# A change to a kernel

A Trainium2 kernel in raw Bass. Each change is traced through the code before it is run; then its result is given, and at the end why.

## The inputs

From the reference program:

~~~python
kernel_name = 'mk_flamingo_gated_d2_seqx_r8_1630c6'
~~~

The reference program's inputs, by name, type and shape:

~~~text
x: float32 [32, 64, 512]
ctx_4096: float32 [32, 64, 512]
g_xattn: float32 [2]
g_ffn: float32 [2]
L0_xattn_Wq: float32 [512, 512]
L0_xattn_bq: float32 [512]
L0_xattn_Wk: float32 [512, 128]
L0_xattn_bk: float32 [128]
L0_xattn_Wv: float32 [512, 128]
L0_xattn_bv: float32 [128]
L0_xattn_Wo: float32 [512, 512]
L0_xattn_bo: float32 [512]
L0_ffn_gate_w: float32 [16, 512]
L0_ffn_bias: float32 [16]
L0_ffn_Wg: float32 [16, 256, 512]
L0_ffn_Wu: float32 [16, 256, 512]
L0_ffn_Wd: float32 [16, 512, 256]
L0_ffn_Sg: float32 [256, 512]
L0_ffn_Su: float32 [256, 512]
L0_ffn_Sd: float32 [512, 256]
L1_xattn_conv_w: float32 [1, 2, 7]
L1_xattn_bn_gamma: float32 [1]
L1_xattn_bn_beta: float32 [1]
L1_ffn_Wb: float32 [512, 512]
L1_ffn_bias: float32 [512]
L1_ffn_Wr: float32 [8, 512]
L1_ffn_A: float32 [8, 16, 512]
L1_ffn_Bm: float32 [8, 512, 16]
~~~

## The kernel

This version passes the check below. Parts that the changes do not touch are left out, as marked.

~~~python
from contextlib import ExitStack
import concourse.bass as bass
from concourse import mybir
F32 = mybir.dt.float32
F32R = mybir.dt.float32r
I32 = mybir.dt.int32
ALU = mybir.AluOpType
ACT = mybir.ActivationFunctionType
AX = mybir.AxisListType.X
P = 128
B, S, D = 32, 64, 512
T = B * S
NT = T // P
KD = D // P
NKV, NG, HD = 8, 4, 16
E, I, TOPK = 16, 256, 4
WGU = KD * 2 * I
WALL = WGU + (I // P) * D
NU = T * TOPK // P + E
NSEL = 38
NSUB = S - NSEL
# ... lines 22 to 25 left out
BIG = 3.0e38
C_GATE, C_RB, C_CONV, C_BN, C_BQ, C_BK, C_BV = 0, 4, 20, 34, 36, 40, 41
C_ALL = 42
def holds(n, least):
    return n >= least if isinstance(n, int) else True
def below(n, limit):
    return n < limit if isinstance(n, int) else True
def block_program(nc, io, stop):
    (x_in, ctxT_in, cst_in, wq_in, wkv_in, wo_in, bo_in, gate_in, wall_in,
     wb_in, aw_in, bm_in, b1_in, out) = io
    with ExitStack() as ctx:
        def sb(name, shape, dt=F32, stack=ctx):
            return stack.enter_context(nc.sbuf_tensor(name, shape, dt))
        def sem(name):
            return ctx.enter_context(nc.semaphore(name))
        bank = [ctx.enter_context(nc.psum_tensor(f"bank{i}", [P, 512], F32)) for i in range(8)]
        X = sb("X", [P, NT, D])
        ctxT = sb("ctxT", [P, KD, T])
        cst = sb("cst", [P, C_ALL])
        tg = sb("tg", [P, 4])
        eps = sb("eps", [P, 1])
        ident = sb("ident", [P, P])
        stats = sb("stats", [P, NT, 6])
        mu = sb("mu", [P, NT])
        va = sb("va", [P, NT])
        dm = sb("dm", [P, NT])
        sd = sb("sd", [P, NT])
        rs = sb("rs", [P, NT])
        nb = sb("nb", [P, NT])
        xn = [sb(f"xn{j}", [P, D]) for j in range(2)]
        neg = sb("neg", [P, 8, S])
        best = sb("best", [P, 8, 8])
        band = sb("band", [P, 2, 384])
        with ExitStack() as s1:
            sb("wraw_kept", [P, WALL], F32, s1)
# ... lines 61 to 84 stand in the diff
            sc = sb("sc", [P, NT, 24], F32, sr)
            scr = sb("scr", [P, NT, 24], F32, sr)
            v8 = sb("v8", [P, NT, 8], F32, sr)
            wsum = sb("wsum", [P, NT], F32, sr)
# ... lines 89 to 95 stand in the diff
            ucnt = sb("ucnt", [P, E], I32, sr)
            ushf = sb("ushf", [P, E], I32, sr)
            unum = sb("unum", [P, E], F32, sr)
            uend = sb("uend", [P, E], F32, sr)
            ubase = sb("ubase", [P, E], F32, sr)
            ones16 = sb("ones16", [P, E], F32, sr)
            uiota = sb("uiota", [1, NU], F32, sr)
            ueid = sb("ueid", [1, NU + 1], F32, sr)
            lower = sb("lower", [P, P], F32, sr)
            onesm = sb("onesm", [P, P], F32, sr)
        with ExitStack() as s2:
            wraw = sb("wraw", [P, 2, WALL], F32, s2)
            wh = sb("wh", [P, 3, WALL], F32R, s2)
            wl = sb("wl", [P, 3, WALL], F32R, s2)
            gw = sb("gw", [P, KD, E], F32, s2)
            gwh = sb("gwh", [P, KD, E], F32R, s2)
            gwl = sb("gwl", [P, KD, E], F32R, s2)
            xh = [sb(f"xh{j}", [P, KD, P], F32R, s2) for j in range(2)]
            xl = [sb(f"xl{j}", [P, KD, P], F32R, s2) for j in range(2)]
            sg = [sb(f"sg{j}", [P, I], F32, s2) for j in range(2)]
            zz = [sb(f"zz{j}", [P, I], F32, s2) for j in range(2)]
            zh = [sb(f"zh{j}", [P, 2, P], F32R, s2) for j in range(2)]
            zl = [sb(f"zl{j}", [P, 2, P], F32R, s2) for j in range(2)]
            yo = [sb(f"yo{j}", [P, D], F32, s2) for j in range(2)]
# ... lines 120 to 126 left out
            zero = sb("zero", [P, D], F32, s2)
# ... lines 128 to 133 left out
        with ExitStack() as s3:
# ... lines 135 to 137 left out
            maps = sb("maps", [P, 2, KD, 2, B], F32, s3)
            bsel = sb("bsel", [P, 2], F32, s3)
            tot = sb("tot", [P, KD, B], F32, s3)
            ones3 = sb("ones3", [P, P], F32, s3)
            zc = sb("zc", [P, 2, KD, B], F32, s3)
            zq = sb("zq", [P, 2, KD, B], F32, s3)
# ... lines 144 to 147 left out
            amap = sb("amap", [P, 2, KD, B], F32, s3)
            asel = [sb(f"asel{j}", [P, KD, P], F32, s3) for j in range(2)]
            wb = sb("wb", [P, KD, D], F32, s3)
            aw = sb("aw", [P, KD, 136], F32, s3)
            bm = sb("bm", [P, D], F32, s3)
            b1 = sb("b1", [P, D], F32, s3)
            wbs = [sb(f"wbs{i}", [P, KD, D], F32R, s3) for i in range(2)]
            aws = [sb(f"aws{i}", [P, KD, 136], F32R, s3) for i in range(2)]
            bms = [sb(f"bms{i}", [P, D], F32R, s3) for i in range(2)]
            fh = [sb(f"fh{j}", [P, KD, P], F32R, s3) for j in range(2)]
            fl = [sb(f"fl{j}", [P, KD, P], F32R, s3) for j in range(2)]
            pr = [sb(f"pr{j}", [P, 16], F32, s3) for j in range(2)]
            prr = [sb(f"prr{j}", [P, 16], F32, s3) for j in range(2)]
            m8 = [sb(f"m8{j}", [P, 8], F32, s3) for j in range(2)]
            nm = [sb(f"nm{j}", [P, 8], F32, s3) for j in range(2)]
            lw = [sb(f"lw{j}", [P, LE], F32, s3) for j in range(2)]
            hw = [sb(f"hw{j}", [P, P], F32, s3) for j in range(2)]
            hth = [sb(f"hth{j}", [P, P], F32R, s3) for j in range(2)]
            htl = [sb(f"htl{j}", [P, P], F32R, s3) for j in range(2)]
            fo = [sb(f"fo{j}", [P, D], F32, s3) for j in range(2)]
        xn_d = nc.dram_tensor("xn_d", (T + P, D), F32, kind="Internal").ap()
        acc_d = nc.dram_tensor("acc_d", (T + P, D), F32, kind="Internal").ap()
        tab_d = nc.dram_tensor("tab_d", (NU * P, 2), I32, kind="Internal").ap()
# ... lines 171 to 177 stand in the diff
            rsig rstep rmm tables scat tab0 ids_in pad_in
            g_in0 g_in1 gid aid u_tx u_hi u_lo u_gu u_sg u_z u_zt u_zh u_zl u_y u_yo add_out0 add_out1
            tstep xload nb_ready y3a w4_hi cpre tot_ps tot_sb
            l3 t_done x3_done d3 c3 m3 r3 mstep carried sel_ready utab sum_step bn_step bn_mm bn_act cstep y3p y3 y3t x3_sum
            konst3 w4_split l4 f_tx f_hi f_lo f_h f_base f_step f_exp f_hw f_ht f_hth f_htl f_out f_fin out_d0 out_d1 x4b""".split()
        sm = {n: sem(n) for n in names}
        block = ctx.enter_context(nc.Block())
        def carry(eng):
            eng.sem_inc(sm["carried"], 1)
        def split3(eng, dst, a, b, k_list, first, last):
            n, m = 0, 3 * len(k_list)
            for k in k_list:
                for ia, ib in ((0, 0), (0, 1), (1, 0)):
                    ins = eng.matmul(dst, a[ia](k), b[ib](k), start=(first and n == 0), stop=(last and n == m - 1),
                                     skip_group_check=True)
                    n += 1
            return ins
        @block.sync
        def _(sp):
            sp.dma_start(cst[:], cst_in).then_inc(sm["cst_in"], 16)
            x_v = x_in.rearrange("(t p) d -> p t d", p=P)
            c_v = ctxT_in.rearrange("(k p) n -> p k n", p=P)
            sp.dma_start(wkv[:].rearrange("p k g m -> p k (g m)"), wkv_in.rearrange("(k p) n -> p k n", p=P)).then_inc(sm["wkv_in"], 16)
            sp.dma_start(ctxT[:, :, 0:512], c_v[:, :, 0:512]).then_inc(sm["ctx_in"], 16)
            sp.dma_start(X[:, 0:4, :], x_v[:, 0:4, :]).then_inc(sm["x_in"], 16)
            sp.dma_start(wq[:].rearrange("p k g m -> p k (g m)"), wq_in.rearrange("(k p) n -> p k n", p=P)).then_inc(sm["watt_in"], 16)
# ... lines 204 to 209 left out
            sp.wait_ge(sm["watt_in"], 16)
            sp.dma_start(wo[:], wo_in.rearrange("g p n -> p g n")).then_inc(sm["watt_in"], 16)
            sp.dma_start(bo[:], bo_in).then_inc(sm["watt_in"], 16)
# ... lines 213 to 288 left out
                sp.wait_ge(sm[f"out_d{j}"], 16 * (NT // 2))
        @block.gpsimd
        def _(pool):
            kc = [0]
            def k0(ins):
                kc[0] += 1
                ins.then_inc(sm["konst"], 1)
                pool.wait_ge(sm["konst"], kc[0])
            k0(pool.memset(ident[:], 0.0))
            k0(pool.memset(eps[:], EPS))
            k0(pool.memset(wide[:], 0.0))
            k0(pool.affine_select(wide[:], wide[:], [[-1, 390]], ALU.not_equal, 1.0, base=P + 3, channel_multiplier=1))
            k0(pool.memset(hmask[:], 1.0))
            for j in range(2):
                k0(pool.memset(vblk[j][:], 0.0))
            k0(pool.affine_select(ident[:], ident[:], [[-1, P]], ALU.not_equal, 1.0, base=0, channel_multiplier=1))
            k0(pool.affine_select(hmask[:], hmask[:], [[-HD, NKV]], ALU.is_ge, 0.0, base=0, channel_multiplier=1))
            for j in range(2):
                k0(pool.memset(vblk[j][0:S, :, 32:33], 1.0))
                k0(pool.memset(vblk[j][S:P, :, 33:34], 1.0))
            k0(pool.affine_select(hmask[:], hmask[:], [[HD, NKV]], ALU.is_ge, 0.0, base=HD - 1, channel_multiplier=-1))
# ... lines 310 to 326 stand in the diff
            for b in range(2):
                prepare(b, b)
            add_bias(0)
            with pool.Fori(1, B // 2) as h:
                for j in range(2):
                    prepare(2 * h + j, j)
                add_bias(h)
            if stop == 1:
                return
            pool.wait_ge(sm["x1_done"], NT)
            k0(pool.memset(zero[:], 0.0))
            k0(pool.memset(ids[:], 0))
            k0(pool.iota(ids[:, :, 0], [[0, NU]], base=T, channel_multiplier=1))
            k0(pool.memset(lower[:], 1.0))
            k0(pool.memset(onesm[:], 1.0))
            k0(pool.memset(ones16[:], 1.0))
            k0(pool.iota(tok[:], [[P, NT]], base=0, channel_multiplier=1))
            k0(pool.iota(uiota[:], [[1, NU]], base=0, channel_multiplier=0, allow_small_or_imprecise_dtypes=True))
            k0(pool.memset(sc[:, :, E:24], -BIG))
            k0(pool.affine_select(lower[:], lower[:], [[1, P]], ALU.is_gt, 0.0, base=0, channel_multiplier=-1))
            pool.dma_start(tab_d.rearrange("(p u) o -> p (u o)", p=P), ids[:].rearrange("p u o -> p (u o)"))\
# ... lines 348 to 351 left out
            pool.tensor_tensor(wl[:, 2, :], wraw[:, 0], wh[:, 2, :].bitcast(F32), ALU.subtract).then_inc(sm["s_split"], 1)
# ... lines 353 to 363 left out
            def gather(n, j):
# ... lines 365 to 371 left out
                carry(pool)
                pool.indirect_dma_start(xn[j][:], None, xn_d, bass.IndirectOffsetOnAxis(ap=gidx[j][:, 0:1], axis=0))\
                    .then_inc(sm[f"g_in{j}"], 16)
            def add_results(n, j):
# ... lines 376 to 382 left out
                carry(pool)
# ... lines 384 to 400 left out
            def k3(ins, wait=True):
                kd[0] += 1
                ins.then_inc(sm["konst3"], 1)
# ... lines 404 to 406 left out
            k3(pool.affine_select(bsel[:], bsel[:], [[-S, 2]], ALU.is_ge, 0.0, base=0, channel_multiplier=1))
            k3(pool.affine_select(bsel[:], bsel[:], [[S, 2]], ALU.is_ge, 0.0, base=S - 1, channel_multiplier=-1))
            k3(pool.memset(pr[0][:], -1.0))
            k3(pool.memset(pr[1][:], -1.0))
            def rest(t, j):
# ... lines 412 to 414 left out
                pool.tensor_tensor(sf[j][:], x3T[:, :, bass.ds(t * P, P)], cf[j][:], ALU.subtract).then_inc(sm["d3"], 1)
# ... lines 416 to 420 left out
            for n, (raw, parts) in enumerate(((wb, wbs), (aw, aws), (bm, bms))):
                pool.wait_ge(sm["w4_hi"], n + 1)
                pool.tensor_tensor(parts[1][:], raw[:], parts[0][:].bitcast(F32), ALU.subtract).then_inc(sm["w4_split"], 1)
            k3(pool.tensor_scalar(b1[:], b1[:], tg[:, 3:4], None, ALU.mult))
            def blend(h):
                t = 2 * h
                mk = ctxT[:, :, bass.ds(t * P, P)].rearrange("p k (b c) -> p k b c", c=S)
                av = asel[0][:].rearrange("p k (b c) -> p k b c", c=S)
                if holds(t, 2):
                    pool.wait_ge(sm["y3"], t - 1)
                pool.tensor_tensor(av, mk, amap[:, 1, :, bass.ds(2 * t, 2)].unsqueeze(3).broadcast_to([P, KD, 2, S]),
                                   ALU.mult).then_inc(sm["y3p"], 1)
                pool.wait_ge(sm["y3p"], t + 1)
                pool.tensor_tensor(av, av, amap[:, 0, :, bass.ds(2 * t, 2)].unsqueeze(3).broadcast_to([P, KD, 2, S]),
# ... lines 435 to 441 left out
            def add_bias4(t):
                pool.wait_ge(sm["l4"], t + 1)
                pool.tensor_tensor(X[:, bass.ds(t, 1), :], X[:, bass.ds(t, 1), :], b1[:].unsqueeze(1), ALU.add)\
# ... lines 445 to 448 left out
        def _(act):
# ... lines 450 to 456 left out
            def proj_out(s, r):
                act.wait_ge(sm["proj_done"], 6 * s + r + 1)
                cols = bass.ds(s * 512, 512)
                dst, at, scale = ((KT[:, cols], C_BK, 1.0), (VT[:, cols], C_BV, 1.0))[r] if r < 2 else \
                    (QT[:, r - 2, cols], C_BQ + r - 2, 0.25)
                act.activation(dst, bank[r % 2][:], ACT.Identity, bias=cst[:, at:at + 1], scale=scale)\
                    .then_inc(sm["proj_out"], 1)
            def stage1a(s):
# ... lines 465 to 470 left out
                for i in range(4):
# ... lines 472 to 475 left out
                    act.copy(xnT[:, :, i * P:(i + 1) * P],
# ... lines 477 to 481 left out
                stage1a(s)
            def exps(u, j):
                act.wait_ge(sm["dif_ready"], u + 1)
                if holds(u, 2):
                    act.wait_ge(sm["pt_done"], u - 1)
                act.activation(prob[j][:], dif[j][:].rearrange("p h k -> p (h k)"), ACT.Exp).then_inc(sm["exp_done"], 1)
            def prob_out(u, j):
                act.wait_ge(sm["pt_done"], u + 1)
                if holds(u, 2):
                    act.wait_ge(sm["pv_done"], u - 1)
                act.copy(probT[j][:].rearrange("p a q -> p (a q)"), bank[2 + j][:]).then_inc(sm["ptc_done"], 1)
            def v_out(b, j):
                act.wait_ge(sm["v_done"], b + 1)
                if holds(b, 2):
                    act.wait_ge(sm["pv_done"], 2 * b - 2)
                v = bank[5][:, 0:P].rearrange("p (a h d) -> p a h d", a=4, h=2)
                act.copy(vblk[j][0:S, :, 0:HD], v[0:S, :, 0, :]).then_inc(sm["v_ready"], 1)
                act.copy(vblk[j][S:P, :, HD:2 * HD], v[S:P, :, 1, :]).then_inc(sm["v_ready"], 1)
            def yT_out(u, i):
                act.wait_ge(sm["yt_done"], u + 1)
# ... lines 502 to 508 stand in the diff
                if below(u, 2 * B - 1):
                    exps(u + 1, (i + 1) % 2)
                if below(u, 2 * B):
                    prob_out(u, i % 2)
                if i % 2 == 1 and below(u, 2 * B - 1):
                    v_out((u + 1) // 2, (i + 1) // 2 % 2)
                if holds(u, 2) and below(u, 2 * B + 2):
                    yT_out(u - 2, (i - 2) % 4)
            v_out(0, 0)
            exps(0, 0)
            for i in range(4):
                att_act(i, i)
            with act.Fori(1, NT - 1) as t:
                for i in range(4):
                    att_act(4 * t + i, i)
            for u in range(2 * B - 4, 2 * B + 2):
                att_act(u, u % 4)
            if stop == 1:
                return
            def hi(p, n, j):
# ... lines 529 to 531 left out
                act.copy(xh[j][:].rearrange("p k n -> p (k n)"), bank[j][:]).then_inc(sm[p + "hi"], 1)
# ... lines 533 to 537 left out
            def z_hi(p, n, j):
# ... lines 539 to 541 left out
                act.copy(zh[j][:].rearrange("p k n -> p (k n)"), bank[4][:, 0:I]).then_inc(sm[p + "zh"], 1)
            def logits_out(n, j):
# ... lines 544 to 546 left out
                act.copy(lgT[j][:], bank[4 + j][0:E, 0:P]).then_inc(sm["a_rtc"], 1)
# ... lines 548 to 556 left out
            act.copy(wh[:, 2, :], wraw[:, 0]).then_inc(sm["s_hi"], 1)
# ... lines 558 to 561 left out
            def r_hi(n, j):
# ... lines 563 to 565 left out
                act.copy(xh[j][:].rearrange("p k n -> p (k n)"), bank[j][:]).then_inc(sm["r_hi"], 1)
# ... lines 567 to 577 left out
            def hi_parts(f):
                act.wait_ge(sm["wraw_in"], 16 * f + 32)
                for half in range(2):
                    cols = slice(half * WALL // 2, (half + 1) * WALL // 2)
                    act.copy(wh[:, bass.ds(f % 3, 1), cols].rearrange("p a n -> p (a n)"),
# ... lines 583 to 636 left out
            def x3_out(t, j):
                act.wait_ge(sm["t_done"], t + 1)
                act.copy(x3T[:, :, bass.ds(t * P, P)], bank[j][:].rearrange("p (k n) -> p k n", k=KD))\
                    .then_inc(sm["x3_done"], 1)
                act.wait_ge(sm["tot_ps"], t + 1)
                act.copy(tot[:, :, bass.ds(2 * t, 2)], bank[6 + j][:, 0:8].rearrange("p (k b) -> p k b", k=KD))\
# ... lines 643 to 657 left out
            for raw, parts in ((wb, wbs), (aw, aws), (bm, bms)):
                act.copy(parts[0][:], raw[:]).then_inc(sm["w4_hi"], 1)
# ... lines 660 to 663 left out
            def blend_odd(h):
# ... lines 665 to 667 left out
                for k in range(KD):
                    for b in range(2):
                        ins = act.activation(asel[1][:, k, b * S:(b + 1) * S],
                                             ctxT[:, k, bass.ds(t * P + b * S, S)], ACT.Identity,
                                             bias=amap[:, 0, k, bass.ds(2 * t + b, 1)],
                                             scale=amap[:, 1, k, bass.ds(2 * t + b, 1)])
                ins.then_inc(sm["y3a"], 1)
# ... lines 675 to 681 left out
            def f_hi(n, j):
# ... lines 683 to 685 left out
                act.copy(fh[j][:].rearrange("p k n -> p (k n)"), bank[j][:]).then_inc(sm["f_hi"], 1)
# ... lines 687 to 690 left out
            def f_hth(n, j):
# ... lines 692 to 694 left out
                act.copy(hth[j][:], bank[6][:, 0:P]).then_inc(sm["f_hth"], 1)
# ... lines 696 to 711 left out
        def _(dve):
# ... lines 713 to 715 left out
            def ln_scale(lo, n, tiles, count):
# ... lines 717 to 719 left out
                for n_, ins in enumerate((
                        lambda: dve.tensor_tensor(mu[:, at], m_e, m_o, ALU.add),
                        lambda: dve.tensor_scalar(mu[:, at], mu[:, at], 0.5, None, ALU.mult),
                        lambda: dve.tensor_tensor(dm[:, at], m_e, m_o, ALU.subtract),
                        lambda: dve.tensor_tensor(dm[:, at], dm[:, at], dm[:, at], ALU.mult),
                        lambda: dve.tensor_tensor(va[:, at], v_e, v_o, ALU.add),
                        lambda: dve.tensor_scalar(va[:, at], va[:, at], 1.0 / D, None, ALU.mult),
                        lambda: dve.scalar_tensor_tensor(va[:, at], dm[:, at], 0.25, va[:, at], ALU.mult, ALU.add))):
                    ins().then_inc(sm["lnvar"], 1)
# ... lines 729 to 732 left out
            def ln_apply(t, j, done):
                return dve.tensor_scalar(xn[j][:], X[:, bass.ds(t, 1), :].rearrange("p a d -> p (a d)"),
                                         mu[:, bass.ds(t, 1)],
                                         rs[:, bass.ds(t, 1)], ALU.subtract, ALU.mult).then_inc(sm[done], 1)
            cc = [0]
            def c(ins):
                cc[0] += 1
                ins.then_inc(sm["cstep"], 1)
# ... lines 741 to 751 left out
            dve.tensor_scalar(cst[:, C_BQ:C_BQ + NG], cst[:, C_BQ:C_BQ + NG], 0.25, None, ALU.mult).then_inc(sm["sum_step"], 1)
# ... lines 753 to 762 left out
            def choose(g, k, blk, rnd):
# ... lines 764 to 766 left out
                src = src.rearrange("p (b c) -> p b c", c=S)
                if rnd == 0:
# ... lines 769 to 772 left out
                    carry(dve)
                for b in range(8):
                    ins = dve.max(best[:, b, :], neg[:, b, :])
                ins.then_inc(sm["tstep"], 1)
                dve.wait_ge(sm["tstep"], c0 + 1)
                if rnd < 3:
                    carry(dve)
                if rnd == 3:
# ... lines 781 to 783 left out
                    carry(dve)
                for b in range(8):
                    ins = dve.match_replace(neg[:, b, :], best[:, b, :], neg[:, b, :], -BIG)
                ins.then_inc(sm["tstep"], 1)
                dve.wait_ge(sm["tstep"], c0 + 2)
                if rnd < 3:
                    carry(dve)
# ... lines 791 to 793 left out
            with dve.Fori(1, 4) as s:
                stage1a(s)
                dve.wait_ge(sm["proj_done"], 6 * s)
                for rnd in range(4):
                    choose(s - 1, 0, s - 1, rnd)
            def shift(u, j):
                dve.wait_ge(sm["s_ready"], u + 1)
                sc_v = bank[j][:].rearrange("p (h k) -> p h k", h=NKV)
                dve.tensor_reduce(mx[j][:], sc_v, AX, ALU.max).then_inc(sm["mx_ready"], 1)
                dve.wait_ge(sm["mx_ready"], u + 1)
                if holds(u, 2):
                    dve.wait_ge(sm["exp_done"], u - 1)
                dve.tensor_tensor(dif[j][:], sc_v, mx[j][:].unsqueeze(2).broadcast_to([P, NKV, S]), ALU.subtract)\
                    .then_inc(sm["dif_ready"], 1)
            def normalise(u, j):
                dve.wait_ge(sm["pv_done"], u + 1)
                o = bank[6][:, 0:136].rearrange("p (a n) -> p a n", a=4)
                dve.reciprocal(rec[j][:], o[:, :, 32:34]).then_inc(sm["rec_ready"], 1)
                dve.wait_ge(sm["rec_ready"], u + 1)
                if holds(u, 2):
                    dve.wait_ge(sm["yt_done"], u - 1)
# ... lines 815 to 820 stand in the diff
                dve.scalar_tensor_tensor(X[:, bass.ds(t, 1), :].rearrange("p a d -> p (a d)"), bank[4][:], tg[:, 0:1],
                                         X[:, bass.ds(t, 1), :].rearrange("p a d -> p (a d)"), ALU.mult, ALU.add)\
                    .then_inc(sm["x1_done"], 1)
                dve.wait_ge(sm["x1_done"], t + 1)
                ln_stats(t)
            def att_dve(u, i):
                if below(u, 2 * B - 1):
# ... lines 828 to 833 stand in the diff
            shift(0, 0)
            for i in range(4):
                att_dve(i, i)
            with dve.Fori(1, NT - 1) as t:
                for i in range(4):
# ... lines 839 to 847 stand in the diff
                return
            dve.wait_ge(sm["x1_done"], NT)
            ln_scale(0, NT, 2 * NT, 5)
            for n, (o, i) in enumerate(((gwh, gw), (gwl, gw))):
                dve.wait_ge(sm["gw_in"], 16)
                if n == 0:
                    dve.tensor_copy(gwh[:], gw[:]).then_inc(sm["sum_step"], 1)
                    dve.wait_ge(sm["sum_step"], 2)
                else:
                    dve.tensor_tensor(gwl[:], gw[:], gwh[:].bitcast(F32), ALU.subtract).then_inc(sm["sum_step"], 1)
            def x2n(n, j):
                if holds(n, 2):
                    dve.wait_ge(sm["r_tx"], n - 1)
                    dve.wait_ge(sm[f"store_in{j}"], 16 * (n // 2))
                ln_apply(n, j, "n2")
            def lo(p, n, j):
                dve.wait_ge(sm[p + "hi"], n + 1)
                dve.tensor_tensor(xl[j][:].rearrange("p k n -> p (k n)"), bank[j][:],
                                  xh[j][:].rearrange("p k n -> p (k n)").bitcast(F32), ALU.subtract)\
                    .then_inc(sm[p + "lo"], 1)
            def z_lo(p, n, j):
                dve.wait_ge(sm[p + "zh"], n + 1)
                dve.tensor_tensor(zl[j][:].rearrange("p k n -> p (k n)"), bank[4][:, 0:I],
                                  zh[j][:].rearrange("p k n -> p (k n)").bitcast(F32), ALU.subtract)\
# ... lines 872 to 886 left out
            def r_lo(n, j):
                dve.wait_ge(sm["r_hi"], n + 1)
                dve.tensor_tensor(xl[j][:].rearrange("p k n -> p (k n)"), bank[j][:],
                                  xh[j][:].rearrange("p k n -> p (k n)").bitcast(F32), ALU.subtract)\
# ... lines 891 to 899 left out
            for n in range(NT - 2, NT):
                route_dve(n, n % 2)
            rc = [0]
            def r(ins, wait=True):
                rc[0] += 1
                ins.then_inc(sm["rstep"], 1)
                if wait:
                    dve.wait_ge(sm["rstep"], rc[0])
            dve.wait_ge(sm["rsig"], 1)
            dve.wait_ge(sm["konst"], KONST2)
            rb = cst[:, C_RB:C_RB + E].unsqueeze(1).broadcast_to([P, NT, E])
            r(dve.tensor_tensor(sc[:, :, 0:E], sc[:, :, 0:E], rb, ALU.add))
            for t in range(NT):
                r(dve.max(v8[:, t, :], sc[:, t, 0:E]), t == NT - 1)
            r(dve.tensor_reduce(wsum[:], v8[:, :, 0:TOPK], AX, ALU.add))
            r(dve.tensor_scalar(wsum[:], wsum[:], 1e-20, None, ALU.add))
            r(dve.reciprocal(wrec[:], wsum[:]))
            r(dve.tensor_scalar(wrec[:], wrec[:], tg[:, 2:3], None, ALU.mult))
            r(dve.memset(v8[:, :, TOPK:8], -BIG))
            for t in range(NT):
                r(dve.match_replace(scr[:, t, :], v8[:, t, :], sc[:, t, :], BIG), t == NT - 1)
# ... lines 921 to 935 stand in the diff
            r(dve.tensor_tensor_scan(uend[:], ones16[:], unum[:], 0.0, ALU.mult, ALU.add))
            r(dve.tensor_tensor(ubase[:], uend[:], unum[:], ALU.subtract))
            r(dve.tensor_scalar(ubase[:], ubase[:], float(P), 1.0, ALU.mult, ALU.add))
            r(dve.tensor_tensor(slot[:], bank[7][:, 0:NT * E].rearrange("p (t e) -> p t e", e=E),
                                pre[:, :, 0:NT].rearrange("p e t -> p t e"), ALU.add))
            r(dve.tensor_tensor(slot[:], slot[:], ubase[:].unsqueeze(1).broadcast_to([P, NT, E]), ALU.add))
            r(dve.tensor_tensor(slot[:], slot[:], sel[:], ALU.mult))
            for t in range(NT):
                r(dve.max(k8[:, t, :], slot[:, t, :]), t == NT - 1)
            r(dve.tensor_scalar(sidx[:], k8[:, :, 0:TOPK], -1.0, None, ALU.add))
            for k in range(TOPK):
                r(dve.tensor_tensor(eq[:], slot[:], k8[:, :, k:k + 1].broadcast_to([P, NT, E]), ALU.is_equal))
                r(dve.tensor_tensor(eq[:], eq[:], sc[:, :, 0:E], ALU.mult))
                r(dve.tensor_reduce(wk[:, :, k], eq[:], AX, ALU.add))
            r(dve.tensor_tensor(wk[:], wk[:], wrec[:].unsqueeze(2).broadcast_to([P, NT, TOPK]), ALU.mult))
            r(dve.tensor_scalar(tix[:], sidx[:], P - 1, None, ALU.bitwise_and))
            r(dve.tensor_scalar(tiy[:], sidx[:], 7, None, ALU.arith_shift_right))
            r(dve.scalar_tensor_tensor(tix[:], tix[:], float(NU), tiy[:], ALU.mult, ALU.add))
            r(dve.tensor_copy(tw[:, :, :, 0], tok[:].unsqueeze(2).broadcast_to([P, NT, TOPK])))
            r(dve.tensor_copy(tw[:, :, :, 1].bitcast(F32), wk[:]))
            dve.sem_inc(sm["tables"], 1)
            def lo_parts(f):
                for half in range(2):
# ... lines 959 to 961 left out
                    ins = dve.tensor_tensor(wl[:, three, cols].rearrange("p a n -> p (a n)"),
                                            wraw[:, two, cols].rearrange("p a n -> p (a n)"),
                                            wh[:, three, cols].rearrange("p a n -> p (a n)").bitcast(F32), ALU.subtract)
                ins.then_inc(sm["w_split"], 1)
            def unit_tables():
                r(dve.tensor_tensor(ule[:], uend[0:1, :].unsqueeze(1).broadcast_to([1, NU, E]),
                                    uiota[:].unsqueeze(2).broadcast_to([1, NU, E]), ALU.is_le))
# ... lines 969 to 1039 left out
            def features_rest(t, j):
                dve.wait_ge(sm["d3"], t + 1)
                dve.tensor_reduce(maps[:, 0, :, 1, bass.ds(2 * t, 2)], sf[j][:].rearrange("p k (b c) -> p k b c", c=S),
                                  AX, ALU.max).then_inc(sm["m3"], 1)
            def features(t, j):
# ... lines 1045 to 1051 left out
                cv = cf[j][:].rearrange("p k (b c) -> p k b c", c=S)
# ... lines 1053 to 1068 left out
            c(dve.tensor_tensor(maps[:, 1, :, 1, :], tot[:], maps[:, 1, :, 0, :], ALU.subtract))
# ... lines 1070 to 1072 left out
            def b_(ins):
                bc[0] += 1
                ins.then_inc(sm["bn_step"], 1)
                dve.wait_ge(sm["bn_step"], bc[0])
            dve.wait_ge(sm["bn_mm"], 1)
            b_(dve.tensor_copy(zc[:], bank[4][:, 0:2 * KD * B].rearrange("p (k r b) -> p r k b", k=KD, r=2)))
            b_(dve.tensor_reduce(part[:], zc[:].rearrange("p r k b -> p r (k b)"), AX, ALU.add))
            dve.wait_ge(sm["bn_mm"], 2)
            b_(dve.tensor_scalar(mean[:], bank[5][:, 0:2], 1.0 / (B * D), None, ALU.mult))
            for rr in range(2):
                b_(dve.tensor_scalar(zc[:, rr], zc[:, rr], mean[:, rr:rr + 1], None, ALU.subtract))
# ... lines 1084 to 1086 left out
            b_(dve.tensor_scalar(var[:], bank[5][:, 0:2], 1.0 / (B * D), None, ALU.mult))
# ... lines 1088 to 1094 left out
            b_(dve.tensor_tensor(amap[:, 1], amap[:, 1], amap[:, 0], ALU.subtract))
# ... lines 1096 to 1128 left out
            def f_lo(n, j):
                dve.wait_ge(sm["f_hi"], n + 1)
                dve.tensor_tensor(fl[j][:].rearrange("p k n -> p (k n)"), bank[j][:],
                                  fh[j][:].rearrange("p k n -> p (k n)").bitcast(F32), ALU.subtract)\
                    .then_inc(sm["f_lo"], 1)
            def f_route(n, j):
                dve.wait_ge(sm["f_h"], n + 1)
                carry(dve)
                hb = bank[4 + j]
                step = [0]
                def q(ins):
                    step[0] += 1
                    ins.then_inc(sm["f_step"], 1)
                    dve.wait_ge(sm["f_step"], NF * n + step[0])
                    if step[0] in (4, 8):
                        carry(dve)
# ... lines 1145 to 1159 left out
                dve.tensor_tensor(hw[j][:].rearrange("p (e r) -> p e r", e=LE), hb[:, 0:P].rearrange("p (e r) -> p e r", e=LE),
                                  lw[j][:].unsqueeze(2).broadcast_to([P, LE, LR]), ALU.mult).then_inc(sm["f_hw"], 1)
            def f_htl(n, j):
                dve.wait_ge(sm["f_hth"], n + 1)
                dve.tensor_tensor(htl[j][:], bank[6][:, 0:P], hth[j][:].bitcast(F32), ALU.subtract).then_inc(sm["f_htl"], 1)
# ... lines 1165 to 1194 left out
        def _(pe):
            pe.wait_ge(sm["konst"], KONST1)
            def turn(dst, src, wait_sem, count):
                for k in range(KD):
                    ins = pe.transpose(dst[:, k * P:(k + 1) * P], src[:, k * P:(k + 1) * P], ident[:])
                ins.then_inc(sm[wait_sem], 1)
            def proj(s, r):
                if r >= 2 or holds(s, 1):
                    pe.wait_ge(sm["proj_out"], 6 * s + r - 1)
                for k in range(KD):
                    w = wkv[:, k, r, :] if r < 2 else wq[:, k, r - 2, :]
                    x = ctxT[:, k, bass.ds(s * 512, 512)] if r < 2 else xnT[:, k, :]
                    ins = pe.matmul(bank[r % 2][:], w, x, start=(k == 0), stop=(k == KD - 1))
                ins.then_inc(sm["proj_done"], 1)
            def stage1a(s):
                pe.wait_ge(sm["ctx_in"], 16 * s + 16)
                for r in range(2):
                    proj(s, r)
                for i in range(4):
                    t = 4 * s + i
                    pe.wait_ge(sm["xn_ready"], t + 1)
                    if holds(t, 2):
                        pe.wait_ge(sm["xnT_ready"], t - 1)
                    turn(bank[2 + i % 2], xn[i % 2], "tx_done", t)
                pe.wait_ge(sm["xnT_ready"], 4 * s + 4)
                if not holds(s, 1):
                    pe.wait_ge(sm["watt_in"], 16)
                for r in range(2, 6):
                    proj(s, r)
            pe.wait_ge(sm["wkv_in"], 16)
            stage1a(0)
# ... lines 1226 to 1240 stand in the diff
                    pe.wait_ge(sm["ptc_done"], u - 1)
                turn(bank[2 + j], prob[j], "pt_done", u)
# ... lines 1243 to 1249 stand in the diff
                pe.wait_ge(sm["ptc_done"], u + 1)
                pe.wait_ge(sm["v_ready"], 2 * (u // 2) + 2)
                if holds(u, 1):
                    pe.wait_ge(sm["yn_ready"], u)
                for a in range(4):
                    ins = pe.matmul(bank[6][:, 34 * a:34 * a + 34], probT[j][:, a, :],
                                    vblk[i // 2 % 2][:, a, :], start=True, stop=True)
                ins.then_inc(sm["pv_done"], 1)
# ... lines 1258 to 1273 stand in the diff
                if i == 2 and holds(u, 4):
                    project(t - 1)
                if i % 2 == 1 and below(u, 2 * B - 1):
                    values((u + 1) // 2, (i + 1) // 2 % 2)
                if holds(u, 1) and below(u, 2 * B + 1):
                    weigh(u - 1, (i - 1) % 4)
                if holds(u, 2) and below(u, 2 * B + 2):
                    y_turn(u - 2, i % 2)
                if below(u, 2 * B - 2):
                    scores(u + 2, (i + 2) % 4)
            scores(0, 0)
            scores(1, 1)
            values(0, 0)
            for i in range(4):
                att_pe(i, i, 0)
            with pe.Fori(1, NT - 1) as t:
                for i in range(4):
                    att_pe(4 * t + i, i, t)
            for u in range(2 * B - 4, 2 * B + 2):
                att_pe(u, u % 4, u // 4)
            project(NT - 1)
# ... lines 1295 to 1298 left out
            def gate_up(p, n, j, at):
# ... lines 1300 to 1302 left out
                w = [(lambda k, m=m: m[:, at, k * D:(k + 1) * D]) for m in (wh, wl)]
                split3(pe, bank[2 + j][:], parts(xh[j], xl[j]), w, range(KD), True, True).then_inc(sm[p + "gu"], 1)
            def z_turn(p, n, j):
# ... lines 1306 to 1308 left out
                for k in range(2):
                    ins = pe.transpose(bank[4][:, k * P:(k + 1) * P], zz[j][:, k * P:(k + 1) * P], ident[:])
                ins.then_inc(sm[p + "zt"], 1)
            def down(p, n, j, at, freed):
# ... lines 1313 to 1315 left out
                w = [(lambda k, m=m: m[:, at, WGU + k * D:WGU + (k + 1) * D]) for m in (wh, wl)]
                split3(pe, bank[5 + j][:], parts(zh[j], zl[j]), w, (0, 1), True, True).then_inc(sm[p + "y"], 1)
            def logits(n, j):
# ... lines 1319 to 1321 left out
                split3(pe, bank[4 + j][0:E, 0:P], parts(gwh, gwl), parts(xh[j], xl[j]), range(KD), True, True)\
# ... lines 1323 to 1409 left out
            def x3_turn(t, j):
# ... lines 1411 to 1415 left out
                for k in range(KD):
                    ins = pe.matmul(bank[6 + j][:, 2 * k:2 * k + 2], xn[j][:, k * P:(k + 1) * P], bsel[:], start=True, stop=True)
                ins.then_inc(sm["tot_ps"], 1)
# ... lines 1419 to 1426 left out
            for ko in range(KD):
                terms = [(ch, ki) for ki in range(max(0, ko - 1), min(KD, ko + 2)) for ch in range(2)]
                for n, (ch, ki) in enumerate(terms):
                    off = P + P * (ko - ki)
                    ins = pe.matmul(bank[4][:, ko * 64:(ko + 1) * 64], band[:, ch, off:off + P],
                                    maps[:, ch, ki].rearrange("p r b -> p (r b)"),
                                    start=(n == 0), stop=(n == len(terms) - 1))
            ins.then_inc(sm["bn_mm"], 1)
# ... lines 1435 to 1455 left out
            def f_low(n, j):
# ... lines 1457 to 1459 left out
                split3(pe, bank[4 + j][:, 0:136], parts(fh[j], fl[j]), parts(*aws), range(KD), True, True)\
# ... lines 1461 to 1466 left out
            def f_base(n, j):
                if holds(n, 2):
                    pe.wait_ge(sm["f_out"], n - 1)
                split3(pe, bank[2 + j][:], parts(fh[j], fl[j]), parts(*wbs), range(KD), True, False)\
                    .then_inc(sm["f_base"], 1)
            def f_up(n, j):
                pe.wait_ge(sm["f_htl"], n + 1)
                split3(pe, bank[2 + j][:], (lambda k: hth[j][:], lambda k: htl[j][:]),
# ... lines 1475 to 1495 left out
def kernel(**inputs):
# ... lines 1497 to 1502 left out
    head = a["L0_xattn_bq"].reshape(NKV, NG, HD).transpose(0, 2, 1).reshape(P, NG)
    cols = [head, a["L0_xattn_bk"][:, None], a["L0_xattn_bv"][:, None]]
    cst = np.concatenate([np.broadcast_to(np.concatenate(rows), (P, C_BQ))] + cols, axis=1)
# ... lines 1506 to 1511 left out
    arrays = {
        "x": a["x"].reshape(T, D),
        "ctxT": a["ctx_4096"].reshape(T, D).T,
        "cst": cst,
        "wq": a["L0_xattn_Wq"].reshape(D, NKV, NG, HD).transpose(0, 2, 1, 3).reshape(D, D),
        "wkv": np.concatenate([a["L0_xattn_Wk"], a["L0_xattn_Wv"]], axis=1),
        "wo": a["L0_xattn_Wo"].reshape(NKV, NG, HD, D).transpose(1, 0, 2, 3).reshape(NG, P, D),
        "bo": np.broadcast_to(a["L0_xattn_bo"], (P, D)),
# ... lines 1520 to 1522 left out
        "aw": np.concatenate([a["L1_ffn_A"].reshape(LE * LR, D), a["L1_ffn_Wr"]]).T,
        "bm": a["L1_ffn_Bm"].transpose(0, 2, 1).reshape(LE * LR, D),
        "b1": np.broadcast_to(a["L1_ffn_bias"], (P, D)),
# ... lines 1526 to 1529 left out
    io.append(nc.dram_tensor("out_0", (T, D), F32, kind="ExternalOutput").ap())
    block_program(nc, io, STOP)
    r = run_bass_kernel_spmd(nc, [arrays], core_ids=[0])
    return r.results[0]["out_0"].reshape(B, S, D)
~~~

## The check

Each version is built for the chip and then run in the instruction-level simulator with its race detector on. The run must end, and the outputs must be finite and agree with the reference within bounds. A version can fail by a data race, a semaphore race, a deadlock, NaN or inf, wrong values, a read of memory that it has not written, or a refusal by the build. The simulator fills memory that was never written with NaN and refuses most reads of bytes that still belong to an earlier tile.

## Change 1, to the kernel above

~~~diff
--- before.py
+++ after.py
@@ -61,24 +61,33 @@
             QT = sb("QT", [P, NG, T], F32, s1)
             KT = sb("KT", [P, T], F32, s1)
             VT = sb("VT", [P, T], F32, s1)
-            xnT = sb("xnT", [P, KD, 512], F32, s1)
-            wq = sb("wq", [P, KD, NG, P], F32, s1)
-            wkv = sb("wkv", [P, KD, 2, P], F32, s1)
             wo = sb("wo", [P, NG, D], F32, s1)
+            woh = sb("woh", [P, NG, D], F32R, s1)
+            wol = sb("wol", [P, NG, D], F32R, s1)
             bo = sb("bo", [P, D], F32, s1)
             hmask = sb("hmask", [P, NKV], F32, s1)
             wide = sb("wide", [P, 390], F32, s1)
-            qTb = [sb(f"qTb{j}", [P, NG, S], F32, s1) for j in range(2)]
-            kblk = [sb(f"kblk{j}", [P, NKV, S], F32, s1) for j in range(2)]
+            kh = sb("kh", [P, S], F32R, s1)
+            kl = sb("kl", [P, S], F32R, s1)
+            qbh = [sb(f"qbh{j}", [P, NG, S], F32R, s1) for j in range(2)]
+            qbl = [sb(f"qbl{j}", [P, NG, S], F32R, s1) for j in range(2)]
+            kbl = [sb(f"kbl{j}", [P, NKV, S], F32R, s1) for j in range(2)]
             vTb = [sb(f"vTb{j}", [P, 2, S], F32, s1) for j in range(2)]
             vblk = [sb(f"vblk{j}", [P, 4, 34], F32, s1) for j in range(2)]
             mx = [sb(f"mx{j}", [P, NKV], F32, s1) for j in range(2)]
-            dif = [sb(f"dif{j}", [P, NKV, S], F32, s1) for j in range(2)]
-            prob = [sb(f"prob{j}", [P, NKV * S], F32, s1) for j in range(2)]
-            probT = [sb(f"probT{j}", [P, 4, P], F32, s1) for j in range(2)]
             rec = [sb(f"rec{j}", [P, 4, 2], F32, s1) for j in range(2)]
             yn = [sb(f"yn{j}", [P, 4, 2, HD], F32, s1) for j in range(2)]
-            yT = sb("yT", [P, NG, P], F32, s1)
+            with ExitStack() as s1a:
+                xnT = sb("xnT", [P, KD, 512], F32, s1a)
+                wq = sb("wq", [P, KD, NG, P], F32, s1a)
+                wkv = sb("wkv", [P, KD, 2, P], F32, s1a)
+            with ExitStack() as s1b:
+                kbh = [sb(f"kbh{j}", [P, NKV, S], F32R, s1b) for j in range(2)]
+                dif = [sb(f"dif{j}", [P, NKV, S], F32, s1b) for j in range(2)]
+                prob = [sb(f"prob{j}", [P, NKV * S], F32, s1b) for j in range(2)]
+                probT = [sb(f"probT{j}", [P, 4, P], F32, s1b) for j in range(2)]
+                yTh = sb("yTh", [P, NG, P], F32R, s1b)
+                yTl = sb("yTl", [P, NG, P], F32R, s1b)
         with ExitStack() as sr:
             sb("wraw_kept2", [P, WALL], F32, sr)
             lgT = [sb(f"lgT{j}", [E, P], F32, sr) for j in range(2)]
@@ -89,7 +98,6 @@
             wrec = sb("wrec", [P, NT], F32, sr)
             sel = sb("sel", [P, NT, E], F32, sr)
             pre = sb("pre", [P, E, NT + 1], F32, sr)
-            scan = sb("scan", [P, E * NT], F32, sr)
             slot = sb("slot", [P, NT, E], F32, sr)
             eq = sb("eq", [P, NT, E], F32, sr)
             k8 = sb("k8", [P, NT, 8], F32, sr)
@@ -171,7 +179,7 @@
         names = """cst_in x_in ctx_in watt_in wkv_in gw_in wraw_in w4_in konst gates
             lnstat lnvar lnsd lnrs
             xn_ready tx_done xnT_ready proj_done proj_out
-            b_ready s_ready mx_ready dif_ready exp_done pt_done ptc_done pv_done rec_ready yn_ready
+            b_ready k_step vt_ready wo_split ytl_done s_ready mx_ready dif_ready exp_done pt_done ptc_done pv_done rec_ready yn_ready
             yt_done ytc_done wo_done x1_done v_done v_ready
             s_hi s_split w_split w_hi n2 store_in0 store_in1 load_in0 load_in1 acc_out0 acc_out1 r_tx r_hi r_lo
             a_tx a_hi a_lo a_rt a_rtc lg_t a_gu a_sg a_z a_zt a_zh a_zl a_y a_x
@@ -310,17 +318,31 @@
             pool.wait_ge(sm["gates"], 1)
             pool.wait_ge(sm["watt_in"], 48)
             k0(pool.tensor_scalar(bo[:], bo[:], tg[:, 0:1], None, ALU.mult))
+            pool.tensor_copy(woh[:], wo[:]).then_inc(sm["wo_split"], 1)
+            pool.wait_ge(sm["wo_split"], 1)
+            pool.tensor_tensor(wol[:], wo[:], woh[:].bitcast(F32), ALU.subtract).then_inc(sm["wo_split"], 1)
             pool.wait_ge(sm["proj_out"], 24)
             def prepare(b, j):
                 if holds(b, 2):
                     pool.wait_ge(sm["s_ready"], 2 * b - 2)
                     pool.wait_ge(sm["v_done"], b - 1)
-                pool.tensor_copy(qTb[j][:], QT[:, :, bass.ds(b * S, S)]).then_inc(sm["b_ready"], 1)
-                kv = KT[:, bass.ds(b * S, S)].unsqueeze(1).broadcast_to([P, NKV, S])
-                pool.tensor_tensor(kblk[j][:], kv, hmask[:].unsqueeze(2).broadcast_to([P, NKV, S]),
+                k, q = KT[:, bass.ds(b * S, S)], QT[:, :, bass.ds(b * S, S)]
+                mask = hmask[:].unsqueeze(2).broadcast_to([P, NKV, S])
+                pool.tensor_copy(kh[:], k).then_inc(sm["k_step"], 1)
+                pool.tensor_copy(qbh[j][:], q).then_inc(sm["b_ready"], 1)
+                pool.wait_ge(sm["k_step"], 2 * b + 1)
+                carry(pool)
+                pool.tensor_tensor(kl[:], k, kh[:].bitcast(F32), ALU.subtract).then_inc(sm["k_step"], 1)
+                pool.tensor_tensor(kbh[j][:], kh[:].bitcast(F32).unsqueeze(1).broadcast_to([P, NKV, S]), mask,
+                                   ALU.mult).then_inc(sm["b_ready"], 1)
+                pool.wait_ge(sm["b_ready"], 4 * b + 1)
+                carry(pool)
+                pool.tensor_tensor(qbl[j][:], q, qbh[j][:].bitcast(F32), ALU.subtract).then_inc(sm["b_ready"], 1)
+                pool.wait_ge(sm["k_step"], 2 * b + 2)
+                pool.tensor_tensor(kbl[j][:], kl[:].bitcast(F32).unsqueeze(1).broadcast_to([P, NKV, S]), mask,
                                    ALU.mult).then_inc(sm["b_ready"], 1)
                 pool.tensor_copy(vTb[j][:], VT[:, bass.ds(b * S, S)].unsqueeze(1).broadcast_to([P, 2, S]))\
-                    .then_inc(sm["b_ready"], 1)
+                    .then_inc(sm["vt_ready"], 1)
             def add_bias(t):
                 pool.tensor_tensor(X[:, bass.ds(t, 1), :], X[:, bass.ds(t, 1), :], bo[:].unsqueeze(1), ALU.add)\
                     .then_inc(sm["x4b"], 1)
@@ -502,7 +524,7 @@
                 if i == 0 and holds(u, 4):
                     act.wait_ge(sm["wo_done"], u // 4)
                 g, b = 2 * (i % 2), i // 2
-                act.copy(yT[:, g:g + 2, b * S:(b + 1) * S],
+                act.copy(yTh[:, g:g + 2, b * S:(b + 1) * S],
                          bank[7][:, 0:P].rearrange("p (g q) -> p g q", g=2))\
                     .then_inc(sm["ytc_done"], 1)
             def att_act(u, i):
@@ -815,6 +837,12 @@
                 dve.tensor_tensor(yn[j][:], o[:, :, 0:32].rearrange("p a (h d) -> p a h d", h=2),
                                   rec[j][:].unsqueeze(3).broadcast_to([P, 4, 2, HD]), ALU.mult)\
                     .then_inc(sm["yn_ready"], 1)
+            def yT_low(u, i):
+                dve.wait_ge(sm["ytc_done"], u + 1)
+                g, b = 2 * (i % 2), i // 2
+                dve.tensor_tensor(yTl[:, g:g + 2, b * S:(b + 1) * S], bank[7][:, 0:P].rearrange("p (g q) -> p g q", g=2),
+                                  yTh[:, g:g + 2, b * S:(b + 1) * S].bitcast(F32), ALU.subtract)\
+                    .then_inc(sm["ytl_done"], 1)
             def residual1(t):
                 dve.wait_ge(sm["wo_done"], t + 1)
                 dve.wait_ge(sm["x4b"], t + 1)
@@ -828,6 +856,8 @@
                     shift(u + 1, (i + 1) % 2)
                 if holds(u, 1) and below(u, 2 * B + 1):
                     normalise(u - 1, (i - 1) % 2)
+                if holds(u, 2) and below(u, 2 * B + 2):
+                    yT_low(u - 2, (i - 2) % 4)
                 if i == 2 and holds(u, 4):
                     residual1((u - 2) // 4 - 1)
             dve.wait_ge(sm["gates"], 1)
@@ -839,9 +869,10 @@
                     if below(t, NT):
                         shift(4 * t + i + 1, (i + 1) % 2)
                         normalise(4 * t + i - 1, (i - 1) % 2)
+                        yT_low(4 * t + i - 2, (i - 2) % 4)
                         if i == 2:
                             residual1(t - 1)
-            for u in range(2 * B - 4, 2 * B + 1):
+            for u in range(2 * B - 4, 2 * B + 2):
                 att_dve(u, u % 4)
             residual1(NT - 1)
             if stop == 1:
@@ -921,15 +952,16 @@
             r(dve.tensor_scalar(sel[:], scr[:, :, 0:E], 1e38, None, ALU.is_gt), False)
             dve.wait_ge(sm["rstep"], rc[0])
             dve.sem_inc(sm["sel_ready"], 1)
+            scan = scr[:].rearrange("p t e -> p (t e)")[:, 0:E * NT]
             r(dve.memset(eq[:], 1.0))
             r(dve.memset(eq[:].rearrange("p t e -> p (t e)")[:, ::NT], 0.0))
             r(dve.memset(pre[:, :, 0], 0.0))
             dve.wait_ge(sm["rmm"], 1)
             r(dve.tensor_copy(slot[:].rearrange("p t e -> p (t e)").rearrange("p (e t) -> p e t", t=NT),
                               bank[7][:, NT * E:2 * NT * E].rearrange("p (t e) -> p e t", e=E)))
-            r(dve.tensor_tensor_scan(scan[:], eq[:].rearrange("p t e -> p (t e)"), slot[:].rearrange("p t e -> p (t e)"),
+            r(dve.tensor_tensor_scan(scan, eq[:].rearrange("p t e -> p (t e)"), slot[:].rearrange("p t e -> p (t e)"),
                                      0.0, ALU.mult, ALU.add))
-            r(dve.tensor_copy(pre[:, :, 1:NT + 1], scan[:].rearrange("p (e t) -> p e t", t=NT)))
+            r(dve.tensor_copy(pre[:, :, 1:NT + 1], scan.rearrange("p (e t) -> p e t", t=NT)))
             r(dve.tensor_scalar(ucnt[:], pre[:, :, NT], float(P - 1), None, ALU.add))
             r(dve.tensor_scalar(ushf[:], ucnt[:], 7, None, ALU.arith_shift_right))
             r(dve.tensor_scalar(unum[:], ushf[:], 1.0, None, ALU.max))
@@ -1226,15 +1258,16 @@
             with pe.Fori(1, 4) as s:
                 stage1a(s)
             pe.wait_ge(sm["proj_out"], 24)
-            pe.wait_ge(sm["watt_in"], 48)
+            pe.wait_ge(sm["wo_split"], 2)
             def scores(u, i):
                 j = i % 2
-                pe.wait_ge(sm["b_ready"], 3 * (u // 2) + 3)
+                pe.wait_ge(sm["b_ready"], 4 * (u // 2) + 4)
                 if holds(u, 2):
                     pe.wait_ge(sm["dif_ready"], u - 1)
                 g, jb = 2 * (i % 2), i // 2 % 2
-                pe.matmul(bank[j][:], qTb[jb][:, g:g + 2, :].rearrange("p g q -> p (g q)"),
-                          kblk[jb][:].rearrange("p h k -> p (h k)"), start=True, stop=True).then_inc(sm["s_ready"], 1)
+                q = [(lambda k, m=m: m[jb][:, g:g + 2, :].rearrange("p g q -> p (g q)")) for m in (qbh, qbl)]
+                kb = [(lambda k, m=m: m[jb][:].rearrange("p h k -> p (h k)")) for m in (kbh, kbl)]
+                split3(pe, bank[j][:], q, kb, (0,), True, True).then_inc(sm["s_ready"], 1)
             def prob_turn(u, j):
                 pe.wait_ge(sm["exp_done"], u + 1)
                 if holds(u, 2):
@@ -1243,7 +1276,7 @@
             def values(b, j):
                 if holds(b, 1):
                     pe.wait_ge(sm["v_ready"], 2 * b)
-                pe.wait_ge(sm["b_ready"], 3 * b + 3)
+                pe.wait_ge(sm["vt_ready"], b + 1)
                 pe.transpose(bank[5][:, 0:P], vTb[j][:].rearrange("p a k -> p (a k)"), ident[:]).then_inc(sm["v_done"], 1)
             def weigh(u, i):
                 j = i % 2
@@ -1258,16 +1291,16 @@
             def y_turn(u, j):
                 pe.wait_ge(sm["yn_ready"], u + 1)
                 if holds(u, 1):
-                    pe.wait_ge(sm["ytc_done"], u)
+                    pe.wait_ge(sm["ytl_done"], u)
                 pe.transpose(bank[7][:, 0:P], yn[j][:].rearrange("p a h d -> p (a h d)"), ident[:])\
                     .then_inc(sm["yt_done"], 1)
             def project(t):
-                pe.wait_ge(sm["ytc_done"], 4 * t + 4)
+                pe.wait_ge(sm["ytl_done"], 4 * t + 4)
                 if holds(t, 1):
                     pe.wait_ge(sm["x1_done"], t)
-                for g in range(NG):
-                    ins = pe.matmul(bank[4][:], yT[:, g, :], wo[:, g, :], start=(g == 0), stop=(g == NG - 1))
-                ins.then_inc(sm["wo_done"], 1)
+                y = [(lambda g, m=m: m[:, g, :]) for m in (yTh, yTl)]
+                w = [(lambda g, m=m: m[:, g, :]) for m in (woh, wol)]
+                split3(pe, bank[4][:], y, w, range(NG), True, True).then_inc(sm["wo_done"], 1)
             def att_pe(u, i, t):
                 if below(u, 2 * B):
                     prob_turn(u, i % 2)
~~~

### Trace

1. Hunks in order.
- SBUF of `s1`: adds `woh`, `wol`, `kh`, `kl`, `qbh`, `qbl`, `kbl`. `xnT`, `wq`, `wkv` move to `s1a`; `kbh`, `dif`, `prob`, `probT`, `yTh`, `yTl` go to `s1b`, over the same bytes.
- `scan` tensor removed from `sr`.
- New semaphores `k_step`, `vt_ready`, `wo_split`, `ytl_done`.
- Pool: splits `wo`; `prepare` now writes `kh`, `kl`, `qbh`, `qbl`, `kbh`, `kbl`, with 4 increments of `b_ready`, 2 of `k_step`, 1 of `vt_ready`.
- Act: `yT_out` writes `yTh` from `bank[7]`.
- DVE: `yT_low` reads `bank[7]` and `yTh`, writes `yTl`; called in `att_dve`, the loop and a tail one trip longer.
- DVE routing: `scan` becomes a view of `scr`.
- PE: waits on `wo_split`, `b_ready` 4 per batch, `vt_ready`, `ytl_done`; `scores` and `project` use `split3`.

2. Space of `s1`, per partition. Persistent: `X` 32768, `ctxT` 32768, `xn` 4096, `neg` 2048, `band` 3072, `ident` 512, `stats` 384, `best` 256, small ones about 570: about 76480 bytes. `WALL` = 2048 + 1024 = 3072, so `wraw_kept` is 12288. `QT` 32768, `KT` and `VT` 16384, `wo`/`woh`/`wol` 24576, `bo` 2048, `wide` 1560, `hmask` 32, `kh`/`kl` 512, `qbh`/`qbl` 4096, `kbl` 4096, `vTb` 1024, `vblk` 1088, `mx`/`rec` 128, `yn` 1024: 101624. `s1a` = 8192 + 8192 + 4096 = 20480. `s1b` = 4096 × 4 + 2048 × 2 = 20480. Total about 198600 bytes. `s2` in the passing code holds `wraw` 24576, `wh`/`wl` 73728, `xh`/`xl` 8192 and more than 16000 of others, above 122100, so the peak does not rise; the 208 KiB figure is 212992. It fits.

3. Does `s1b` overwrite `s1a` while it is still read? PE reads `xnT`, `wq`, `wkv` only in `proj`; `proj_out` reaching 24 follows the last `proj_done`. Pool writes `kbh` after `pool.wait_ge(sm["proj_out"], 24)`. `dif` follows `s_ready`, `prob` follows `dif_ready`, `probT` follows `pt_done`, `yTh` follows `yt_done`, `yTl` follows `ytc_done`; all descend from `scores`, behind PE's own `proj_out` 24 wait. Each part is written before it is read. Ordered.

4. `wo` split. Pool waits `watt_in` 48, writes `woh`, waits `wo_split` 1, writes `wol`. PE waits `wo_split` 2. Each count has one possible source; closed.

5. `b_ready` in `prepare(0, 0)`. Increments in issue order: `qbh` copy (1), `kbh` product (2), then `pool.wait_ge(sm["b_ready"], 4 * b + 1)`, `qbl` (3), `kbl` (4). The wait for value 1 is meant for the `qbh` copy, which `qbl` reads. When it is reached, two increments are outstanding, `qbh` and `kbh`. Does a line order the `qbh` increment before the `kbh` one? The only wait between them is `pool.wait_ge(sm["k_step"], 2 * b + 1)`, met by the `kh` copy, which was issued before the `qbh` copy and so says nothing about it. The order then rests on Pool's queue. The Trainium skill's page "PSUM — Partial Sum Buffer" calls the ScalarE, VectorE and GpSimdE queues strict FIFO. Its page "GPSIMD Engine Reference" says an instruction completes when all eight cores are done, and core k serves its own 16 partitions of each instruction in turn. Every core therefore ends its share of `qbh` before its share of `kbh`, so value 1 cannot come from `kbh` alone. All increments of `b_ready` come from Pool. For b = 1 the wait is 5, with 3 and 4 from the earlier batch ahead in the same queue; b = 31 waits 125. The wait is met by the intended instruction.

6. `k_step` and reuse of the single `kh`, `kl`. For b = 0: `kh` copy gives 1, wait 1; `kl` gives 2, wait 2. For b = 1: 3 and 4; b = 31: 63 and 64. Reads after writes are waited on: `kl` and `kbh` after `kh`, `kbl` after `kl`. Now the overwrites. In `prepare(1, 1)`, `holds(b, 2)` is false and `pool.tensor_copy(kh[:], k)` comes first. Its earlier readers are `kl` (batch 0), covered by the wait for `k_step` 2, and the `kbh` product. That product gave `b_ready` 2, but Pool waited only for `b_ready` 1, and `k_step` 2 belongs to `kl`, issued before it. No semaphore wait covers the read of `kh` by `kbh[0]` before `kh` is rewritten.

7. The same question for `kl`. `kbl[0]` reads `kl` and gives `b_ready` 4. The next write of `kl`, in `prepare(1, 1)`, follows only `wait_ge(k_step, 3)`, met by the `kh` copy of batch 1. That copy is issued after the `kbl[0]` product, so by the in-order completion of step 5 it implies the product is done. For `kh` no such wait stands between: after `kbh[0]` come `qbl`, `kbl`, `vTb`, then the copy, with waits only on earlier instructions. For b ≥ 2, `s_ready` ≥ 2b − 2 covers batch b − 2 only, so the pair batch b − 1 against b has the same form. Both accesses are elementwise on the same 128 partitions, each core reading and rewriting its own partitions in FIFO order, three instructions apart. The GpSimd warning concerns partitions written by a different core, which does not arise. On these facts the write after read is ordered by the per-core queue, not by a semaphore; whether the race detector accepts that is not stated in the Trainium skill.

8. PE waits. `scores(0)` and `scores(1)` wait `b_ready` 4, `scores(63)` waits 128 = 4 × 32. `values(b)` waits `vt_ready` b + 1. Overwrites of `qbh[j]`, `kbh[j]`, `kbl[j]` wait `s_ready` 2b − 2, the last score of batch b − 2. `split3` with `k_list` `(0,)` gives three matmuls, `start` on the first, 128 × 512 into `bank[j]`.

9. `bank[7]` chain. `y_turn(u)` waits `ytl_done` u; act copies after `yt_done` u + 1; `yT_low(u)` waits `ytc_done` u + 1, so ACT and DVE never read the bank together. Calls: u = 0, 1 from `att_dve(2..3)`, 2 to 57 in the loop (t = 1 to 14), 58 to 63 in the tail: 64, matching `project(15)`. Overwrite of `yTl` at u = 4 follows `ytc_done` 5, whose copy waited `wo_done` 1. Covered transitively.

10. Deadlock at trip 6. PE: `project(0)` needs `ytl_done` 4, from `yT_low(3)` in `att_dve(5)`, needing `y_turn(3)` in `att_pe(5)`. DVE trip 6: `yT_low(4)` needs act's `yT_out(4)`, needing `wo_done` 1 and `y_turn(4)` of `att_pe(6)`, which needs `yn_ready` 5 and `ytl_done` 4, both from trip 5. `residual1(0)` follows. `project(1)` needs it only at trip 10. No cycle.

11. `scan` over `scr`: 256 of 384 columns. The last printed read of `scr` is the `is_gt` into `sel`, followed by `dve.wait_ge(sm["rstep"], rc[0])`. Removing `scan` shifts later `sr` tensors down 1024 bytes; the writers of `s2` tensors over them are partly left out. Operands: the split matmuls take F32R on both sides, engine reads use `.bitcast(F32)`, Pool touches no PSUM.

12. Weighing. No fault is certain. The riskiest new access is `pool.tensor_copy(kh[:], k)` over the read by the `kbh` product, closed only by Pool's per-core order; next is the `b_ready` 4b + 1 wait with two increments in flight. All cross-engine accesses are closed by waits, and the three-term split keeps accuracy. The forecast is a pass, with a race report on Pool the main alternative.

Verdict before the run: it passes the check (chance of passing: 57 in 100).

### Result

The version failed with a data race.

~~~text
RaceCondition: Single-core race (core 0)
WRITE(kh) without proper synchronization with prior op READ(kh) which is Pool instruction #26, but this WRITE is only synchronized with Pool instructions through #25.
Prior Instruction I-312 :  PL TensorTensor out=[dt.float32r@kbh0_set:[[512, 128], [1, 512]]] in=[dt.float32@kh_set:[[64, 128], [0, 8], [1, 64]], dt.float32@hmask_set:[[8, 128], [1, 8], [0, 64]]] op=AluOpType.mult  update:S[b_ready]++1
Current Instruction I-319 :  PL TensorCopy out=[dt.float32r@kh_set:[[64, 128], [1, 64]]] in=[dt.float32@KT_set+64:[[2048, 128], [1, 64]]]  update:S[k_step]++1
~~~

## Trying a fix

Steps 6 and 7 found this fault. `Pool instruction #26` is the `kbh0` product that reads `kh`; the write is the `kh` copy from `KT_set+64`, batch 1, covered only through #25, the `kl` subtraction behind `k_step` 2. Raising the existing `b_ready` wait to `4 * b + 2` supplies the product's completion.

~~~diff
--- before.py
+++ after.py
@@ -336,5 +336,5 @@
                 pool.tensor_tensor(kbh[j][:], kh[:].bitcast(F32).unsqueeze(1).broadcast_to([P, NKV, S]), mask,
                                    ALU.mult).then_inc(sm["b_ready"], 1)
-                pool.wait_ge(sm["b_ready"], 4 * b + 1)
+                pool.wait_ge(sm["b_ready"], 4 * b + 2)
                 carry(pool)
                 pool.tensor_tensor(qbl[j][:], q, qbh[j][:].bitcast(F32), ALU.subtract).then_inc(sm["b_ready"], 1)
~~~

The wait now counts both outstanding increments, `qbh` and `kbh`, so every later `kh` copy is ordered after the product that read it. Both instructions precede the wait, so it cannot deadlock, and no count or byte changes. `kl` is rewritten only after `k_step` 2b + 1 of its own batch, met by a copy issued after the old `kbl` product. The remaining risk is a hidden fault in the buffers reused after attention, whose guards are partly left out. Chance of passing: 77 in 100.

The patched version passed the check.

The pass bears out that the missing wait was the fault reported; the patched version was not run on a chip. The patch cures it with a true completion wait at `4 * b + 2` and keeps the whole change. It also makes `qbl` wait for the `kbh` product, which `qbl` does not read. The same count might instead be awaited after the `kbl` product, leaving the old wait as it was; that was not run.

## Why change 1 failed

The rule comes from the message: before Pool overwrites a tile, a wait or an explicit drain has to cover its earlier Pool reader, a wait through the increment of that reader or of a later Pool compute instruction; queue order alone does not count. The kernel before the change had no `kh`: its `prepare` wrote only tiles that PE reads, guarded by `s_ready` and `v_done`. Both accesses stay on the same partitions, so likely only the checker objects (not run on a chip).

The trace in hindsight. Step 6 found the exact pair: "No semaphore wait covers the read of `kh` by `kbh[0]` before `kh` is rewritten." Step 7 let it go as "ordered by the per-core queue, not by a semaphore" and left the race detector's view open. Step 12 then called it "closed only by Pool's per-core order", said "No fault is certain" and forecast a pass.

The unchecked assumption was that the detector credits queue order alone between two Pool instructions. The printed code pointed the other way: `k0` waits after every instruction it wraps, and the new `prepare` waits before each Pool read of Pool-written data. The gap lay in straight-line code, `prepare(0, 0)` then `prepare(1, 1)`, met on every schedule. Step 12 ranked it as the riskiest access; it should have been the forecast.

The second suspect, the `b_ready` `4 * b + 1` wait of step 5, drew no report in batch 0 before the run stopped at the `kh` copy. The patched version replaces it with `4 * b + 2`, so its pass says nothing of the old count in later batches. The counts in steps 8 and 9 and the `s1` sums of step 2 recount correctly. The `s2` figure of step 2 cannot be recounted: the printed `s2` lines give 121600 bytes, below the 122104 of `s1`, and the rest stands in lines left out.

To carry over. When a change makes Pool overwrite a tile that Pool has read, check that a wait or an explicit drain before the overwrite covers the last such read, a wait through the increment of that read or of a later Pool compute instruction. If neither does, forecast a race report, even where both accesses share an engine and partitions.
